# A change to a kernel

A Trainium2 kernel in raw Bass. Each change is traced through the code before it is run; then its result is given, and at the end why.

## The inputs

The reference program's inputs, by name, type and shape:

~~~text
L0_attn_x: float32 [4, 512, 128]
L0_attn_W_dq: float32 [64, 128]
L0_attn_W_uq: float32 [128, 64]
L0_attn_W_dkv: float32 [64, 128]
L0_attn_W_uk: float32 [128, 64]
L0_attn_W_uv: float32 [128, 64]
L0_attn_W_o: float32 [128, 128]
L0_ffn_router_w: float32 [128, 8]
L0_ffn_w0_kernel: float32 [8, 128, 688]
L0_ffn_w1_kernel: float32 [8, 128, 688]
L0_ffn_wo_kernel: float32 [8, 688, 128]
L1_attn_Wq: float32 [128, 128]
L1_attn_Wk: float32 [128, 128]
L1_attn_Wv: float32 [128, 128]
L1_attn_Wo: float32 [128, 128]
L1_attn_bo: float32 [128]
L1_ffn_Wr1: float32 [128, 32]
L1_ffn_br1: float32 [32]
L1_ffn_Wr2: float32 [32, 8]
L1_ffn_br2: float32 [8]
L1_ffn_Ws1: float32 [128, 512]
L1_ffn_bs1: float32 [512]
L1_ffn_Ws2: float32 [512, 128]
L1_ffn_bs2: float32 [128]
L1_ffn_We1: float32 [8, 128, 512]
L1_ffn_be1: float32 [8, 512]
L1_ffn_We2: float32 [8, 512, 128]
L1_ffn_be2: float32 [8, 128]
~~~

## The kernel

This version passes the check below. Parts that the changes do not touch are left out, as marked.

~~~python
from contextlib import ExitStack
import concourse.bass as bass
from concourse import mybir
F32 = mybir.dt.float32
F32R = mybir.dt.float32r
BF16 = mybir.dt.bfloat16
ALU = mybir.AluOpType
ACT = mybir.ActivationFunctionType
AX = mybir.AxisListType.X
P = 128
BATCH, SEQ, C = 4, 512, 128
TOK = BATCH * SEQ
TILES = TOK // P
QT = SEQ // P
BLOCKS = TOK // 512
EPS = 1e-5
G, E = 8, 8
GTOK = TOK // G
CAP = (int(2.0 * GTOK / E) + 3) // 4 * 4
HID0 = 688
HCH = -(-HID0 // P)
# ... lines 22 to 27 stand in the diff
E1 = E + 1
RH = C // 4
# ... lines 30 to 33 left out
NH = 16
HD = C // NH
KVL = 64
# ... lines 37 to 44 left out
MAX_SECOND = {0: 1, 2: 4, 4: 7, 7: 11}
WEIGH = [(kt, q, q + (SEQ - P * kt) // 2) for kt in range(QT) for q in (P * kt, P * kt + (SEQ - P * kt) // 2)][:5]
# ... lines 47 to 52 stand in the diff
CONST_N = 0
for _name, _n in CONST_PARTS:
    CONST_AT[_name] = (CONST_N, CONST_N + _n)
    CONST_N += _n
def constants():
    import numpy as np
    t = np.zeros((P, CONST_N), np.float32)
    def part(name):
        a, b = CONST_AT[name]
        return t[:, a:b]
# ... lines 63 to 76 stand in the diff
    part("k_one")[:, 0] = np.where((lane == MROW) | (lane == MROW + 1), 1.0, 0.0)
    return t
class Chain:
    def __init__(self, eng, sem):
        self.eng, self.sem, self.n, self.i, self.per = eng, sem, 0, None, 0
    def step(self, ins):
        self.need(self.mark(ins))
# ... lines 84 to 87 left out
    def need(self, n):
# ... lines 89 to 95 left out
def program(nc, a, const, out):
    ctx = ExitStack()
    with ctx:
        where = {}
        def sb(name, shape, dt=F32):
            where[name] = -(-nc.sbuf_base // 32) * 32
            return ctx.enter_context(nc.sbuf_tensor(name, shape, dt))
        def over(name, under, skip, shape, dt):
            return nc.alloc_sbuf_tensor_at(name, shape, dt, offset=where[under] + skip)
# ... lines 105 to 108 left out
        K = sb("consts", [P, CONST_N])
        def const_part(name):
            lo, hi = CONST_AT[name]
            return K[:, lo:hi]
        IDENT, IOTA = const_part("ident"), const_part("iota")
        REV, SLOT0 = const_part("rev"), const_part("slot0")
        Q_LO, K_LO, K_ONE = const_part("q_lo"), const_part("k_lo"), const_part("k_one")
        ident_b = sb("ident_b", [P, P], BF16)
        upper_b = sb("upper_b", [P, P], BF16)
        ones_b = sb("ones_b", [P, P], BF16)
        sel_b = sb("sel_b", [P, E * P], BF16)
        mask_qk_b = sb("mask_qk_b", [P, P], BF16)
        mask_kq_b = sb("mask_kq_b", [P, P], BF16)
        ones = sb("ones", [1, P])
        X = sb("X", [P, TILES, C])
        normed = sb("normed", [P, 2 * TOK])
        XN = normed[:, 0:TOK].rearrange("p (t c) -> p t c", t=TILES)
# ... lines 126 to 134 left out
        def tt(name):
            return sb(name, [P, TILES])
# ... lines 137 to 144 stand in the diff
        aarena = sb("aarena", [P, max(10 * SEQ, E1 * HID1)], F32R)
        at = [(2 * HID0 + HCH * C) * n for n in range(2)]
        w0_s = [warena[:, o:o + HID0] for o in at]
# ... lines 148 to 159 stand in the diff
        br1c = sb("br1c", [RH, 1])
        wr2 = sb("wr2", [RH + 1, E])
        be1c = sb("be1c", [P, E1, ICH])
        be2c = sb("be2c", [P, E1])
        u1 = sb("u1", [P, E1, HID1])
        d1 = sb("d1", [P, E1, ICH, C])
        u1l = over("u1_low", "u1", 0, [P, E1, HID1], F32R)
        d1l = over("d1_low", "d1", 0, [P, E1, ICH, C], F32R)
        u1h = over("u1_high", "aarena", 0, [P, E1, HID1], F32R)
        d1h = over("d1_high", "warena", 0, [P, E1, ICH, C], F32R)
        eo_f = eo[:, :, :, :].rearrange("p g e c -> p (g e c)")
        h1 = eo_f[0:RH + 1, 0:TOK]
        wpad = sb("wpad", [P, TILES, VW])
        wide_f = wide[:, :, :].rearrange("p t s -> p (t s)")
# ... lines 174 to 182 left out
        part, total = eo_f[:, TOK:TOK + 512], eo_f[:, TOK + 512:TOK + 1024]
        wT = eo_f[0:VW, TOK + 1024:TOK + 1024 + TOK // 2].bitcast(BF16)
        awk, at = {}, 0
# ... lines 186 to 192 stand in the diff
        wq_rep = sb("wq_rep", [P, NH, 4, HD])
        wk_rep = sb("wk_rep", [P, NH, 4, HD])
        wv = sb("wv", [C, C])
        wqkv = sb("wqkv", [P, 3 * C])
        woT1 = sb("woT1", [C, C])
# ... lines 198 to 216 left out
        hmax, hsum, hrec = [sb(n, [P, 4, NH]) for n in ("hmax", "hsum", "hrec")]
        pvs = sb("pvs", [P, 2, NH, HD])
# ... lines 219 to 224 stand in the diff
            sem(n) for n in "x_in const_in aw_in f0_in f1_in consts_up zeros_up x_out".split()]
        vec_self, act_self, pool_self = sem("vec_self"), sem("act_self"), sem("pool_self")
        prep_ps, prep_sb = sem("prep_ps"), sem("prep_sb")
# ... lines 228 to 234 stand in the diff
        MX = "qkv_ps qkv prod max sub ex pv_free pv o o_out rows ot_ps ot out_ps x"
        PH = [sems("f0a", F0), sems("at0", AT), sems("f0b", F0),
# ... lines 237 to 243 left out
        def head_products(u, slot, q0, q1):
            n = q1 - q0
            q4 = qk_t[:, slot, 0:C].rearrange("p (q d) -> p q d", q=NH)[:, q0:q1, :].unsqueeze(2).to_broadcast([P, n, NH, HD])
# ... lines 247 to 255 stand in the diff
                for part in range(2):
                    eng.dma_start(qs[j][MROW + part:MROW + part + 97:32, :].bitcast(F32), nm[:, part, :].bitcast(F32))\
# ... lines 258 to 267 stand in the diff
                sp.dma_start(w0_s[n], a["L0_ffn_w0_kernel"][e, :, :].rearrange("e m h -> m (e h)"))\
# ... lines 269 to 274 left out
                sp.dma_start(wo_s[n][0:HSZ[-1], HCH - 1, :], wo[HP * (HCH - 1):HID0, :]).then_inc(s[f"w_up{n}"], 16)
# ... lines 276 to 287 left out
            def mixing(s):
                with sp.Fori(0, BATCH) as i:
# ... lines 290 to 295 left out
                    rows = heads_d[bass.ds(i, 1), :, :, :].rearrange("b h s d -> (b h s d)")
# ... lines 297 to 307 left out
            sp.wait_ge(x_out, 64)
        @block.gpsimd
        def _(pool):
# ... lines 311 to 314 left out
            pool.memset(wk_rep[:, :, :, :], 0.0)
            pool.memset(wpad[:, :, :], 0.0).then_inc(zeros_up, 1)
# ... lines 317 to 328 stand in the diff
                    pool.tensor_copy(va[j][:, :, :, 0:HD],
                                     vtok[:, bass.ds(4 * b, 4), 4 * HD * j:4 * HD * (j + 1)]
# ... lines 331 to 361 left out
                def step(u, j, first=False, last=False):
                    if not last:
                        products(u + 1, (j + 1) % 4)
                    if not first:
                        weigh(u - 1, (j + 3) % 4)
                    less_max(u, j)
# ... lines 368 to 377 left out
            def bias_row(s):
# ... lines 379 to 389 stand in the diff
                    pool.wait_ge(s["silu"], k + 1)
                    pool.tensor_tensor(hid_l[:, k % RING, :], hid_f[:, k % RING, :],
                                       hid_h[:, k % RING, :].bitcast(F32), ALU.subtract).then_inc(s["rest_s"], 1)
                def add(i, e):
# ... lines 394 to 398 left out
                    pool.tensor_tensor(total if e == E - 1 else part, part, wout[:, e % 2, :], ALU.add).then_inc(s["sum"], 1)
# ... lines 400 to 412 left out
        def _(act):
# ... lines 414 to 425 left out
            act.dma_start(wr2[0:RH, :], a[f1 + "Wr2"]).then_inc(f1_in, 16)
            act.dma_start(wr2[RH:RH + 1, :], a[f1 + "br2"].rearrange("(o e) -> o e", o=1)).then_inc(f1_in, 16)
            act.dma_start(u1[:, 0:E, :], a[f1 + "We1"].rearrange("e c i -> c e i")).then_inc(f1_in, 16)
            act.dma_start(u1[:, E, :], a[f1 + "Ws1"]).then_inc(f1_in, 16)
            for e in range(E):
                act.dma_start(d1[:, e, :, :], a[f1 + "We2"][e].rearrange("(c p) o -> p c o", p=P)).then_inc(f1_in, 16)
            act.dma_start(d1[:, E, :, :], a[f1 + "Ws2"].rearrange("(c p) o -> p c o", p=P)).then_inc(f1_in, 16)
            def norm(s):
                act.wait_ge(ln["var"], s["half"] + 1)
                act.activation(std[:, :], std[:, :], ACT.Sqrt).then_inc(ln["std"], 1)
                for q in range(4):
# ... lines 437 to 457 stand in the diff
                        for c in range(HCH):
                            m = HSZ[c]
                            k = 2 * HCH * i + HCH * n + c
                            act.wait_ge(s["up"], k + 1)
                            act.wait_ge(s["hid"], k + 1)
                            act.activation(gel[0:m, c % 2, :], B[c % 2][0:m, :], ACT.Gelu_apprx_tanh)\
                               .then_inc(s["gelu"], 1)
# ... lines 465 to 476 stand in the diff
                    act.wait_ge(s["h1_ps"], q + 1)
# ... lines 478 to 519 left out
                def step(u, j, base, do):
                    n = base
                    for x in range(8):
                        kt, rp = x // 2, x % 2
                        q0 = P * kt
                        act.wait_ge(s["st"], 8 * u + x + 1)
                        act.activation(pt[:, kt, 2 * rp:2 * rp + 2, q0:SEQ], pairs[1 + rp][:, :, q0:SEQ],
                                       ACT.Exp, scale=SCALE).then_inc(s["exp"], 1)
                        if x in (0, 4) and "a" in do:
                            hi(n, x // 4)
                            n += 1
                        if x == 1 and "o" in do:
                            act.wait_ge(s["pv"], u)
                            act.activation(osb, B[7], ACT.Copy).then_inc(s["os"], 1)
                        if x == 2 and "m" in do:
                            max_hi(n, u + 1, (j + 1) % 4)
                            n += 1
# ... lines 537 to 552 left out
            def mixing(s):
# ... lines 554 to 579 left out
                for u in range(12, TILES):
                    if u + 2 < TILES:
                        evacuate(u + 2, (u + 2) % 4)
# ... lines 583 to 591 stand in the diff
        @block.vector
        def _(dve):
            ch = Chain(dve, vec_self)
            def bc(col, n=E):
# ... lines 596 to 638 stand in the diff
                ch.step(ins)
                for t in range(TILES):
                    ins = dve.bn_aggr(mv[:, t, :], stats[:, t, :])
                ch.step(ins)
                dve.tensor_scalar(std[:, :], mv[:, :, 1], EPS, None, ALU.add).then_inc(ln["var"], 1)
# ... lines 644 to 648 left out
                if s["split"] is not None:
                    for q in range(BLOCKS):
                        dve.wait_ge(ln["xt"], BLOCKS * s["half"] + q + 1)
                        cols = slice(512 * q, 512 * q + 512)
                        dve.tensor_tensor(XTL[:, cols], B[q % 2], XTH[:, cols].bitcast(F32), ALU.subtract)\
                           .then_inc(ln["xl"], 1)
            def softmax(s, bank):
# ... lines 656 to 658 left out
                dve.tensor_tensor(lg[:, :, :], lps, bc(top[:, :]), ALU.subtract).then_inc(s["shifted"], 1)
# ... lines 660 to 663 left out
            def first_max(src, gate, one_hot):
                ch.step(dve.tensor_reduce(gate[:, :], src[:, :, :], AX, ALU.max))
                ch.step(dve.tensor_tensor(eq[:, :, :], src[:, :, :], bc(gate[:, :]), ALU.is_equal))
# ... lines 667 to 701 stand in the diff
                       .then_inc(s["disp"], 1)
                with dve.Fori(0, E // 2) as i:
                    for n in range(2):
                        for c in range(HCH):
                            m = HSZ[c]
# ... lines 707 to 724 stand in the diff
                first_max(raw, gate1, m1)
                ch.step(dve.scalar_tensor_tensor(rest[:, :, :], m1[:, :, :], -2.0, raw[:, :, :], ALU.mult, ALU.add))
                first_max(rest, gate2, m2)
                dve.tensor_tensor(e2t[:, :], gate2[:, :], gate1[:, :], ALU.subtract).then_inc(s["dlt"], 1)
# ... lines 729 to 796 left out
                def split(n, u, j, k):
                    dve.wait_ge(s["a_full"], n + 1)
                    dve.wait_ge(s["a_hi"], 2 * u + k + 1)
                    dst, lo = ((qs, Q_LO), (ks, K_LO))[k]
                    dve.scalar_tensor_tensor(dst[j], qk_hi[:, k, :].bitcast(F32), lo, B[projected(n)], ALU.mult, ALU.add)\
                       .then_inc(s["a_free"], 1)
# ... lines 803 to 830 left out
                def step(u, b, j, base, do):
                    n = base
                    for x in range(8):
                        if "b" in do:
                            maxima(u + 2, (j + 2) % 4, MAX_FIRST[x])
                        if x == 7 and "o" in do:
                            heads_add(n - 1, u - 1, b if j else b - 1, (j + 3) % 4)
                        if x in (1, 5) and "a" in do:
                            split(n, u + 3, (j + 3) % 4, x // 4)
                            n += 1
                        if x == 3 and "m" in do:
                            max_lo(n, u + 1, (j + 1) % 4)
                            n += 1
                        if x == 6 and "o" in do:
                            heads_out(n, u - 1)
                            n += 1
                        if "b" in do and x in MAX_SECOND:
                            maxima(u + 2, (j + 2) % 4, MAX_SECOND[x])
# ... lines 849 to 870 left out
            def mixing(s):
# ... lines 872 to 881 left out
                def step(u, j, score=True, total=True, out=True):
                    summed = ch.n
                    if score:
                        dve.wait_ge(s["qkv"], u + 1)
                        made = ch.mark(dve.tensor_tensor(*head_products(u, j, 0, NH - POOL_HEADS), ALU.mult))
                    if out:
                        ch.need(summed)
                        inverse = ch.mark(dve.reciprocal(hrec[:, (j + 2) % 4, :], hsum[:, (j + 2) % 4, :]))
                        outputs(u - 2, (j + 2) % 4)
                    if score:
                        ch.need(made)
                        dve.wait_ge(s["prod"], u + 1)
                        p4 = prod[:, j % 2, :].rearrange("p (q k d) -> p q k d", q=NH, k=NH)
                        reduced = ch.mark(dve.tensor_reduce(sc_t[:, j, :, :], p4, AX, ALU.add))
                    if out:
                        ch.need(inverse)
                        divide(u - 2, (j + 2) % 4)
                    if score:
                        ch.need(reduced)
                        dve.tensor_reduce(hmax[:, j, :], sc_t[:, j, :, :], AX, ALU.max).then_inc(s["max"], 1)
                    if total:
                        dve.wait_ge(s["ex"], u)
                        ch.mark(dve.tensor_reduce(hsum[:, (j + 3) % 4, :], pr_t[:, (j + 3) % 4, :, :], AX, ALU.add))
# ... lines 905 to 921 left out
                step(16, 0, score=False)
# ... lines 923 to 970 stand in the diff
                    if t % 4 == 0 and t >= 8:
                        pe.wait_ge(ln["xt"], BLOCKS * s["half"] + t // 4 - 1)
                        if s["split"] is not None:
                            pe.wait_ge(ln["xl"], BLOCKS * s["split"] + t // 4 - 1)
                    ins = pe.transpose(B[(t // 4) % 2][:, P * (t % 4):P * (t % 4) + P], XN[:, t, :], IDENT)
                    if t % 4 == 3:
# ... lines 977 to 985 stand in the diff
                ins.then_inc(s["logits"], 1)
                def par(m, k):
                    return m.rearrange("p (g k) e -> p g k e", k=2)[:, :, k, :]
                pe.wait_ge(s["m1"], 1)
                ps = B[3][:, 0:TILES * E].rearrange("p (t e) -> p t e", e=E)
# ... lines 991 to 994 left out
                ps = B[4][:, 0:TILES * E].rearrange("p (t e) -> p t e", e=E)
# ... lines 996 to 1002 left out
                for g in range(G):
                    if g >= 2:
                        pe.wait_ge(s["ei"], g - 1)
# ... lines 1006 to 1013 stand in the diff
                        pe.wait_ge(s[f"w_up{n}"], 64 * i + 64)
                        xin = ei[:, bass.ds(2 * i + n, 1), :, :].rearrange("p e g c -> p (e g c)")
                        def down(c):
                            if c == 0:
                                pe.wait_ge(s["eo"], 2 * i + n + 1)
                            pe.wait_ge(s["hid"], 2 * HCH * i + HCH * n + c + 3)
# ... lines 1020 to 1023 left out
                        for c in range(HCH):
                            m = HSZ[c]
                            hc = slice(HP * c, HP * c + m)
                            pe.wait_ge(s["hid"], 2 * HCH * i + HCH * n + c + 1)
                            pe.matmul(B[c % 2][0:m, :], w0_s[n][:, hc], xin, start=True, stop=True)
                            pe.matmul(B[2 + c % 2][0:m, :], w1_s[n][:, hc], xin, start=True, stop=True)\
# ... lines 1030 to 1072 stand in the diff
                    if q >= 2:
                        pe.wait_ge(s["h1"], q - 1)
                    cols = slice(512 * q, 512 * q + 512)
                    parts(B[4 + q % 2][0:RH, :], wr1_h[:, :], wr1_l[:, :], XTH[:, cols], XTL[:, cols]).then_inc(s["h1_ps"], 1)
                pe.wait_ge(s["ones_row"], 1)
                pe.wait_ge(s["h1"], BLOCKS)
# ... lines 1079 to 1081 left out
                def up(k, block, e, c):
                    if not (isinstance(k, int) and k < ICH):
                        pe.wait_ge(s["silu"], k - ICH + 1)
                    cols = bass.ds(512 * block, 512)
                    h = slice(P * c, P * c + P)
                    parts(B[c], u1h[:, e, h], u1l[:, e, h], XTH[:, cols], XTL[:, cols]).then_inc(s["up"], 1)
# ... lines 1088 to 1094 stand in the diff
                    if i == 2:
# ... lines 1096 to 1104 left out
                pe.wait_ge(s["silu"], BLOCKS * ICH)
# ... lines 1106 to 1120 left out
                def turn(i):
                    pe.wait_ge(s["sum"], (E - 1) * (i + 1))
                    if not (isinstance(i, int) and i == 0):
                        pe.wait_ge(s["x"], i)
                    for k in range(4):
                        ins = pe.transpose(B[5][:, P * k:P * k + P], total[:, P * k:P * k + P], IDENT)
                    ins.then_inc(s["out"], 1)
                def block(i, first=False, last=False):
                    for e in range(E):
                        for c in range(ICH):
# ... lines 1131 to 1136 left out
                            pe.wait_ge(s["rest"], E * ICH * i + ICH * e + c + 1)
# ... lines 1138 to 1146 left out
                block(BLOCKS - 1, last=True)
# ... lines 1148 to 1153 stand in the diff
                        pe.wait_ge(s["a_free"], n)
                    w = (wq_rep, wk_rep)[k][:, 4 * j:4 * j + 4, :, :].rearrange("p r s d -> p (r s d)")
                    pe.matmul(B[projected(n)], w, XT[:, bass.ds(SEQ * b, SEQ)], start=True, stop=True).then_inc(s["a_full"], 1)
# ... lines 1157 to 1168 left out
                def rows(u, j, g):
# ... lines 1170 to 1208 left out
                def step(u, b, j, base, do):
                    n = base
                    pe.wait_ge(s["a_free"], base)
                    pe.wait_ge(s["nm_dma"], 32 * (u + 1))
                    for x in range(8):
                        if "b" in do:
                            rows(u + 2, (j + 2) % 4, MAX_FIRST[x])
                        scores(u, j, x)
                        if x == 0 and "a" in do:
                            project(n, b + 1 if j else b, (j + 3) % 4, 0)
                            n += 1
                        if x == 2 and "m" in do:
                            max_rows(n, u + 1, (j + 1) % 4)
                            n += 1
                        if x == 4 and "a" in do:
                            project(n, b + 1 if j else b, (j + 3) % 4, 1)
                            n += 1
                        if x == 6 and "o" in do:
                            heads_turn(n, u - 1)
                            n += 1
                        if "b" in do and x in MAX_SECOND:
                            rows(u + 2, (j + 2) % 4, MAX_SECOND[x])
                        if x < 2 and "o" in do:
                            weigh(u - 1, (j + 3) % 4, *WEIGH_LAST[x])
                        if x > 2:
                            weigh(u, j, *WEIGH[x - 3])
# ... lines 1235 to 1258 left out
            def mixing(s):
# ... lines 1260 to 1273 left out
                for t in range(TILES):
                    pe.wait_ge(ln["xt"], BLOCKS * s["half"] + t // 4 + 1)
# ... lines 1276 to 1279 left out
                    if t in (9, 13):
# ... lines 1281 to 1290 stand in the diff
INPUTS = ["L0_attn_x", "L0_attn_W_dq", "L0_attn_W_uq", "L0_attn_W_dkv", "L0_attn_W_uk", "L0_attn_W_uv", "L0_attn_W_o",
# ... lines 1292 to 1295 left out
def kernel(**inputs):
# ... lines 1297 to 1306 left out
    const = nc.dram_tensor("in_const", (P, CONST_N), F32, kind="ExternalInput").ap()
# ... lines 1308 to 1311 left out
~~~

## The check

Each version is built for the chip and then run in the instruction-level simulator with its race detector on. The run must end, and the outputs must be finite and agree with the reference within bounds. A version can fail by a data race, a semaphore race, a deadlock, NaN or inf, wrong values, a read of memory that it has not written, or a refusal by the build. The simulator fills memory that was never written with NaN and refuses most reads of bytes that still belong to an earlier tile. The race detector takes semaphore waits and drains, with what follows from them, as order. Queue order serves between TensorE's matmuls and transposes, except in the row-tile case below; on another engine it does not order a compute instruction's write after an earlier compute instruction's read, whatever the distance. It also counts as data races, when nothing orders them, two engines on one PSUM bank and 32-partition quadrant, reads included; two matmuls from different row tiles of one tiling mode into one bank and quadrant; and two Pool instructions in which different Q7 cores both read or both write the same 16 partitions, the cores being counted from each operand's start partition. A wait on an engine's compute instruction covers its earlier compute instructions. Most reads of SBUF or PSUM bytes last written under another tensor's name are refused, padding included.

## Change 1, to the kernel above

~~~diff
--- before.py
+++ after.py
@@ -22,6 +22,8 @@
 HP = 8 * -(-HID0 // (8 * HCH))
 HSZ = [min(HP, HID0 - HP * c) for c in range(HCH)]
 SLOTS = E * CAP
+TURN = [2, 4]
+OUT0 = [2, 3, 4, 7]
 EP = SLOTS // P
 HID1 = 512
 ICH = HID1 // P
@@ -47,6 +49,7 @@
 WEIGH_LAST = [(QT - 2, SEQ - P, SEQ), (QT - 1, SEQ - P, SEQ)]
 VW = 32
 F1_LOADS = E + 7
+SPLITS = 2 * E1 + 1
 CONST_PARTS = [("ident", P), ("iota", SLOTS), ("upper", P), ("mask_qk", P), ("mask_kq", P),
                ("sel", E * P), ("rev", E), ("slot0", E), ("q_lo", 1), ("k_lo", 1), ("k_one", 1)]
 CONST_AT = {}
@@ -63,14 +66,14 @@
     row = np.arange(P)[:, None]
     col = np.arange(P)[None, :]
     part("ident")[:] = row == col
-    part("iota")[:] = np.arange(SLOTS)
+    part("iota")[:] = 1 + np.arange(SLOTS)
     part("upper")[:] = row < col
     part("mask_qk")[:] = np.where(col > row, NEG, 0.0)
     part("mask_kq")[:] = np.where(row > col, NEG, 0.0)
     for e in range(E):
         part("sel")[e:WPARTS * E:E, e * P:(e + 1) * P] = 1.0
     part("rev")[:] = E - np.arange(E)
-    part("slot0")[:] = CAP * np.arange(E)
+    part("slot0")[:] = 1 + CAP * np.arange(E)
     lane = np.arange(P) % 32
     part("q_lo")[:, 0] = np.where(lane // HD == 1, -1.0, 0.0)
     part("k_lo")[:, 0] = np.where(lane // HD == 2, -1.0, np.where((lane == MROW) | (lane == MROW + 1), 1.0, 0.0))
@@ -137,8 +140,8 @@
         lg, ex, raw, eq, key, m1, rest, m2, tmp8 = [te("r_" + n) for n in
                                                    "lg ex raw eq key m1 rest m2 tmp8".split()]
         m1_b, m1c_b, m2_b = te("r_m1b", BF16), te("r_m1cb", BF16), te("r_m2b", BF16)
-        top, sm, rs, km, gate1, gate2, val1, val2, slot1, slot2 = [tt("t_" + n) for n in
-                                                                   "top sm rs km gate1 gate2 val1 val2 slot1 slot2".split()]
+        top, sm, rs, km, gate1, gate2, slot1, slot2 = [tt("t_" + n) for n in
+                                                                   "top sm rs km gate1 gate2 slot1 slot2".split()]
         w1t, w2t, e2t, dent = [tt("t_" + n) for n in "w1 w2 e2 den".split()]
         rw = sb("rw", [P, E])
         warena = sb("warena", [P, max(2 * (2 * HID0 + HCH * C), E1 * HID1)])
@@ -148,12 +151,13 @@
         w1_s = [warena[:, o + HID0:o + 2 * HID0] for o in at]
         wo_s = [warena[:, o + 2 * HID0:o + 2 * HID0 + HCH * C].rearrange("p (c m) -> p c m", c=HCH) for o in at]
         wide = sb("wide", [P, TILES, SLOTS])
-        dsp = sb("dsp", [P, 2, SLOTS])
+        dsp = over("dsp", "aarena", 0, [P, 4, SLOTS], F32)
+        cmb = over("cmb", "aarena", 4 * 4 * SLOTS, [P, 4, SLOTS], F32)
+        cmb_tmp = over("cmb_tmp", "aarena", 4 * 8 * SLOTS, [P, 2, SLOTS], F32)
         ei = sb("ei", [P, E, G, CAP])
         eo = sb("eo", [P, G, E, CAP])
         gel = normed[:, 0:2 * 512].rearrange("p (k s) -> p k s", k=2)
         hid = normed[:, 2 * 512:(2 + HCH) * 512].rearrange("p (c s) -> p c s", c=HCH)
-        cmb_tmp = sb("cmb_tmp", [P, 2, SLOTS])
         wr1 = sb("wr1", [P, RH])
         wr1_h = sb("wr1_h", [P, RH], F32R)
         wr1_l = sb("wr1_l", [P, RH], F32R)
@@ -186,7 +190,7 @@
         for n, rows, cols in (("dq", KVL, C), ("uq", C, KVL), ("dkv", KVL, C), ("uk", C, KVL), ("uv", C, KVL),
                               ("o", C, C), ("q1", C, C), ("k1", C, C), ("v1", C, C), ("o1", C, C),
                               ("uqT", KVL, C), ("woT0", C, C), ("mqT", C, C), ("keffT", KVL, C), ("veff", KVL, C), ("be1_rows", E1 * ICH, P), ("be2_rows", E1, C)):
-            awk[n] = wide_f[0:rows, at:at + cols]
+            awk[n] = eo_f[0:rows, at:at + cols]
             at += cols
         uqT, woT0, mqT, keffT, veff, be1_rows, be2_rows = [awk[n] for n in
                                                           "uqT woT0 mqT keffT veff be1_rows be2_rows".split()]
@@ -219,6 +223,11 @@
         heads_d = nc.dram_tensor("heads_d", (BATCH, NH, SEQ, HD), F32).ap()
         orec = sb("orec", [P, 16])
         otmp = sb("otmp", [P, 16, HD])
+        prepared = [(uqT, KVL, C), (woT0, C, C), (wq_rep[:, :, 0:3, :], C, C), (mqT, C, C), (keffT, KVL, C), (veff, KVL, C),
+                    (wk_rep[:, :, 0:3, :], C, C), (wv[:, :], C, C)] + \
+                   [(wqkv[:, C * n:C * n + C], C, C) for n in range(3)] + \
+                   [(woT1[:, :], C, C), (be1c[:, :, :].rearrange("p e c -> p (e c)"), P, E1 * ICH), (be2c[:, :], P, E1)]
+        repeated = (2, 6)
         pairs = [ctx.enter_context(nc.psum_tensor(f"banks{n}", [P, 2, 512], F32)) for n in range(4)]
         B = [pairs[n // 2][:, n % 2, :] for n in range(8)]
         x_in, const_in, aw_in, f0_in, f1_in, consts_up, zeros_up, x_out = [
@@ -228,7 +237,7 @@
         ln = sems("ln", "var std xn xt_ps xt xl")
         split_h, split_l = sem("split_h"), sem("split_l")
         F0 = ("logits shifted ex m1 p1 m1c p2 gates disp disp_ps ei w_up0 w_up1 up gelu hid down eo cmb "
-              "eot_ps eot ct_ps ct out out_free")
+              "eot_ps eot ct_ps ct out x")
         F1 = ("ones_row h1_ps h1 logits shifted ex dlt e2 wpad wt_ps wt wb_ps wb up silu hi rest_s rest down shared "
               "wout sum out x")
         AT = ("v_ps v va a_full a_hi a_free qk mx_ps mx nm_hi nm nm_dma st exp pv os heads")
@@ -247,9 +256,11 @@
             k4 = qk_t[:, slot, C:2 * C].rearrange("p (k d) -> p k d", k=NH).unsqueeze(1).to_broadcast([P, n, NH, HD])
             return prod[:, slot % 2, :].rearrange("p (q k d) -> p q k d", q=NH, k=NH)[:, q0:q1, :, :], q4, k4
         def expert_weights(n):
-            if n < E1:
-                return u1[:, n, :], u1h[:, n, :], u1l[:, n, :]
-            return [w[:, n - E1, :, :].rearrange("p c o -> p (c o)") for w in (d1, d1h, d1l)]
+            if n == 0:
+                return wr1[:, :], wr1_h[:, :], wr1_l[:, :]
+            if n <= E1:
+                return u1[:, n - 1, :], u1h[:, n - 1, :], u1l[:, n - 1, :]
+            return [w[:, n - 1 - E1, :, :].rearrange("p c o -> p (c o)") for w in (d1, d1h, d1l)]
         def nm_dmas(eng, s, units):
             for u, j in units:
                 eng.wait_ge(s["nm"], u + 1)
@@ -258,10 +269,10 @@
                        .then_inc(s["nm_dma"], 16)
         @block.sync
         def _(sp):
-            sp.dma_start(K[:, :], const).then_inc(const_in, 16)
             xv = a["L0_attn_x"].rearrange("b (t p) c -> p (b t) c", p=P)
             for q in range(4):
                 sp.dma_start(X[:, 4 * q:4 * q + 4, :], xv[:, 4 * q:4 * q + 4, :]).then_inc(x_in, 16)
+            sp.dma_start(K[:, :], const).then_inc(const_in, 16)
             sp.dma_start(rw[:, :], a["L0_ffn_router_w"]).then_inc(f0_in, 16)
             def load_expert(s, n, e):
                 e = bass.ds(e, 1)
@@ -317,12 +328,13 @@
             def combine_rows(s):
                 pool.wait_ge(s["gates"], 1)
                 for t in range(TILES):
+                    if t >= 4:
+                        pool.wait_ge(s["ct_ps"], t - 3)
                     for n, (sl, gate) in enumerate(((slot1, gate1), (slot2, gate2))):
                         ins = pool.tensor_scalar(cmb_tmp[:, n, :], IOTA, sl[:, t:t + 1], gate[:, t:t + 1],
                                                  ALU.is_equal, ALU.mult)
                     ch.step(ins)
-                    ins = pool.tensor_tensor(wide[:, t, :], cmb_tmp[:, 0, :], cmb_tmp[:, 1, :], ALU.add)
-                    ins.then_inc(s["cmb"], 1)
+                    pool.tensor_tensor(cmb[:, t % 4, :], cmb_tmp[:, 0, :], cmb_tmp[:, 1, :], ALU.add).then_inc(s["cmb"], 1)
                     pool.wait_ge(s["cmb"], t + 1)
             def values(s):
                 def fill(b, j):
@@ -379,11 +391,11 @@
                 pool.wait_ge(ln["xt"], BLOCKS * s["half"] + 1)
                 pool.memset(h1[RH:RH + 1, :], 1.0).then_inc(s["ones_row"], 1)
             def split_weights():
-                for n in range(2 * E1):
+                for n in range(SPLITS):
                     full, hi, lo = expert_weights(n)
                     pool.wait_ge(split_h, n + 1)
                     pool.tensor_tensor(lo, full, hi.bitcast(F32), ALU.subtract).then_inc(split_l, 1)
-                pool.wait_ge(split_l, 2 * E1)
+                pool.wait_ge(split_l, SPLITS)
             def mixture1(s):
                 bias_row(s)
                 for k in range(BLOCKS * ICH):
@@ -437,21 +449,31 @@
                     act.wait_ge(ln["xt_ps"], BLOCKS * s["half"] + q + 1)
                     dst = XT if s["split"] is None else XTH
                     act.activation(dst[:, 512 * q:512 * q + 512], B[q % 2], ACT.Copy).then_inc(ln["xt"], 1)
-            def high_weights(first):
+            def high_weights():
                 act.wait_ge(f1_in, 16 * F1_LOADS)
-                for n in range(first, first + E1):
+                for n in range(SPLITS):
                     full, hi, _ = expert_weights(n)
                     act.activation(hi, full, ACT.Copy).then_inc(split_h, 1)
-            def mixture0(s, split):
+            def take(k):
+                dst, rows, cols = prepared[k]
+                act.wait_ge(prep_ps, k + 1)
+                src = B[k % 2][0:rows, 0:cols]
+                if k in repeated:
+                    src = src.rearrange("p (h d) -> p h d", h=NH).unsqueeze(2).to_broadcast([P, NH, 3, HD])
+                act.activation(dst, src, ACT.Copy).then_inc(prep_sb, 1)
+            def mixture0(s, first):
                 norm(s)
-                if split:
-                    high_weights(0)
                 act.wait_ge(s["shifted"], 1)
                 act.activation(ex[:, :, :], lg[:, :, :], ACT.Exp).then_inc(s["ex"], 1)
+                if first:
+                    act.wait_ge(zeros_up, 1)
                 for g in range(G):
                     act.wait_ge(s["disp_ps"], g + 1)
                     act.activation(ei[:, :, g, :], B[5 + g % 2].rearrange("p (e c) -> p e c", e=E), ACT.Copy)\
                        .then_inc(s["ei"], 1)
+                    if first:
+                        for k in range(2 * g, min(2 * g + 2, len(prepared))):
+                            take(k)
                 act.sem_inc(s["eo"], 1)
                 with act.Fori(0, E // 2) as i:
                     for n in range(2):
@@ -465,12 +487,12 @@
                         act.wait_ge(s["down"], 2 * i + n + 1)
                         act.activation(eo[:, :, bass.ds(2 * i + n, 1), :].rearrange("p g e c -> p g (e c)"),
                                        B[4].rearrange("p (g c) -> p g c", g=G), ACT.Copy).then_inc(s["eo"], 1)
-                if split:
-                    high_weights(E1)
                 for g in range(G):
                     act.wait_ge(s["eot_ps"], g + 1)
                     act.activation(ei[:, g, :, :].rearrange("p a b -> p (a b)"), B[g % 2], ACT.Copy)\
                        .then_inc(s["eot"], 1)
+                if not first:
+                    high_weights()
             def mixture1(s):
                 norm(s)
                 for q in range(BLOCKS):
@@ -583,9 +605,9 @@
                     exponentials(u, u % 4)
                 turned(BATCH - 2)
                 turned(BATCH - 1)
-            mixture0(PH[0], False)
+            mixture0(PH[0], True)
             attention(PH[1])
-            mixture0(PH[2], True)
+            mixture0(PH[2], False)
             mixture1(PH[3])
             mixing(PH[4])
             mixture1(PH[5])
@@ -596,43 +618,13 @@
                 return col.unsqueeze(2).to_broadcast([P, TILES, n])
             def bce(row):
                 return row.unsqueeze(1).to_broadcast([P, TILES, E])
-            dve.wait_ge(const_in, 16)
-            dve.tensor_copy(ident_b[:, :], IDENT)
-            dve.tensor_copy(upper_b[:, :], const_part("upper"))
-            dve.tensor_copy(sel_b[:, :], const_part("sel"))
-            dve.tensor_copy(mask_qk_b[:, :], const_part("mask_qk"))
-            dve.tensor_copy(mask_kq_b[:, :], const_part("mask_kq")).then_inc(consts_up, 1)
-            def prep():
-                dve.wait_ge(zeros_up, 1)
-                k = 0
-                def take(dst, rows, cols):
-                    nonlocal k
-                    dve.wait_ge(prep_ps, k + 1)
-                    dve.tensor_copy(dst, B[k % 2][0:rows, 0:cols]).then_inc(prep_sb, 1)
-                    k += 1
-                def rep(dst):
-                    nonlocal k
-                    dve.wait_ge(prep_ps, k + 1)
-                    for cp in range(3):
-                        ins = dve.tensor_copy(dst[:, :, cp, :], B[k % 2][:, 0:C].rearrange("p (h d) -> p h d", h=NH))
-                    ins.then_inc(prep_sb, 1)
-                    k += 1
-                take(uqT, KVL, C)
-                take(woT0, C, C)
-                rep(wq_rep)
-                take(mqT, C, C)
-                take(keffT, KVL, C)
-                take(veff, KVL, C)
-                rep(wk_rep)
-                take(wv[:, :], C, C)
-                for n in range(3):
-                    take(wqkv[:, C * n:C * n + C], C, C)
-                take(woT1[:, :], C, C)
-                take(be1c[:, :, :].rearrange("p e c -> p (e c)"), P, E1 * ICH)
-                take(be2c[:, :], P, E1)
-                dve.wait_ge(f1_in, 16 * F1_LOADS)
-                ch.step(dve.tensor_copy(wr1_h[:, :], wr1[:, :]))
-                dve.tensor_tensor(wr1_l[:, :], wr1[:, :], wr1_h[:, :].bitcast(F32), ALU.subtract).then_inc(prep_sb, 1)
+            def tables():
+                dve.wait_ge(const_in, 16)
+                dve.tensor_copy(ident_b[:, :], IDENT)
+                dve.tensor_copy(upper_b[:, :], const_part("upper"))
+                dve.tensor_copy(sel_b[:, :], const_part("sel"))
+                dve.tensor_copy(mask_qk_b[:, :], const_part("mask_qk"))
+                dve.tensor_copy(mask_kq_b[:, :], const_part("mask_kq")).then_inc(consts_up, 1)
             def norm(s):
                 for t in range(TILES):
                     ins = dve.bn_stats(stats[:, t, :], X[:, t, :])
@@ -667,35 +659,37 @@
                 ch.step(dve.tensor_tensor(key[:, :, :], eq[:, :, :], bce(REV), ALU.mult))
                 ch.step(dve.tensor_reduce(km[:, :], key[:, :, :], AX, ALU.max))
                 ch.step(dve.tensor_tensor(one_hot[:, :, :], key[:, :, :], bc(km[:, :]), ALU.is_equal))
-            def slots(ps, one_hot, val, slot):
-                ch.step(dve.tensor_scalar(eq[:, :, :], ps, float(CAP), None, ALU.is_lt))
-                ch.step(dve.tensor_tensor(one_hot[:, :, :], one_hot[:, :, :], eq[:, :, :], ALU.mult))
+            def kept(ps, one_hot):
+                ch.step(dve.scalar_tensor_tensor(one_hot[:, :, :], ps, float(CAP), one_hot[:, :, :], ALU.is_lt, ALU.mult))
+            def slots(ps, one_hot, slot):
                 ch.step(dve.tensor_tensor(tmp8[:, :, :], ps, bce(SLOT0), ALU.add))
                 ch.step(dve.tensor_tensor(tmp8[:, :, :], tmp8[:, :, :], one_hot[:, :, :], ALU.mult))
-                ch.step(dve.tensor_reduce(slot[:, :], tmp8[:, :, :], AX, ALU.add))
-                ch.step(dve.tensor_reduce(val[:, :], one_hot[:, :, :], AX, ALU.add))
-                ch.step(dve.scalar_tensor_tensor(slot[:, :], slot[:, :], -1.0, val[:, :], ALU.add, ALU.add))
-            def mixture0(s):
+                return dve.tensor_reduce(slot[:, :], tmp8[:, :, :], AX, ALU.add)
+            def mixture0(s, first):
                 norm(s)
+                if first:
+                    tables()
+                dve.sem_inc(s["hid"], 2)
                 softmax(s, B[2])
                 first_max(raw, gate1, m1)
-                ch.step(dve.tensor_tensor(tmp8[:, :, :], raw[:, :, :], m1[:, :, :], ALU.mult))
-                ch.step(dve.tensor_tensor(rest[:, :, :], raw[:, :, :], tmp8[:, :, :], ALU.subtract))
+                ch.step(dve.scalar_tensor_tensor(rest[:, :, :], m1[:, :, :], 0.5, raw[:, :, :], ALU.is_lt, ALU.mult))
                 first_max(rest, gate2, m2)
                 dve.tensor_copy(m1_b[:, :, :], m1[:, :, :])
                 dve.tensor_copy(m2_b[:, :, :], m2[:, :, :]).then_inc(s["m1"], 1)
                 dve.wait_ge(s["p1"], 1)
-                slots(B[3][:, 0:TILES * E].rearrange("p (t e) -> p t e", e=E), m1, val1, slot1)
+                places = B[3][:, 0:TILES * E].rearrange("p (t e) -> p t e", e=E)
+                kept(places, m1)
                 dve.tensor_copy(m1c_b[:, :, :], m1[:, :, :]).then_inc(s["m1c"], 1)
-                dve.tensor_tensor(gate1[:, :], gate1[:, :], val1[:, :], ALU.mult).then_inc(s["hid"], 2)
-                dve.wait_ge(s["hid"], 2)
+                ch.step(slots(places, m1, slot1))
                 dve.wait_ge(s["p2"], 1)
-                slots(B[4][:, 0:TILES * E].rearrange("p (t e) -> p t e", e=E), m2, val2, slot2)
-                dve.tensor_tensor(gate2[:, :], gate2[:, :], val2[:, :], ALU.mult).then_inc(s["gates"], 1)
+                places = B[4][:, 0:TILES * E].rearrange("p (t e) -> p t e", e=E)
+                kept(places, m2)
+                slots(places, m2, slot2).then_inc(s["gates"], 1)
+                dve.wait_ge(s["gates"], 1)
                 for t in range(TILES):
-                    d = t % 2
-                    if t >= 2:
-                        dve.wait_ge(s["disp_ps"], t // 2)
+                    d = t % 4
+                    if t >= 4:
+                        dve.wait_ge(s["disp_ps"], t // 2 - 1)
                     dve.tensor_scalar(dsp[:, d, :], IOTA, slot1[:, t:t + 1], None, ALU.is_equal).then_inc(s["disp"], 1)
                     dve.wait_ge(s["disp"], 2 * t + 1)
                     dve.scalar_tensor_tensor(dsp[:, d, :], IOTA, slot2[:, t:t + 1], dsp[:, d, :], ALU.is_equal, ALU.add)\
@@ -707,18 +701,19 @@
                             dve.wait_ge(s["gelu"], 2 * HCH * i + HCH * n + c + 1)
                             dve.tensor_tensor(hid[0:m, c, :], gel[0:m, c % 2, :], B[2 + c % 2][0:m, :], ALU.mult)\
                                .then_inc(s["hid"], 1)
-                for t in range(TILES):
-                    dve.wait_ge(s["ct_ps"], t + 1)
-                    dve.tensor_copy(dsp_ct[t % 2], B[2 + t % 2]).then_inc(s["ct"], 1)
-                    if t % 4 == 3:
-                        add_half(s, t // 4, B[4 + (t // 4) % 2])
-            dsp_ct = [dsp[:, 0, :], dsp[:, 1, :]]
+                            if c in TURN:
+                                k = TURN.index(c)
+                                dve.wait_ge(s["ct_ps"], 4 * i + 2 * n + k + 1)
+                                dve.tensor_copy(wide[:, bass.ds(4 * i + 2 * n + k, 1), :].rearrange("p t s -> p (t s)"),
+                                                B[5 + k]).then_inc(s["ct"], 1)
+                for q in range(BLOCKS):
+                    add_half(s, q, B[OUT0[q]])
             def add_half(s, q, ps):
                 dve.wait_ge(s["out"], q + 1)
                 xq = X[:, 4 * q:4 * q + 4, :].rearrange("p t c -> p (t c)")
                 ins = dve.scalar_tensor_tensor(xq, ps, 0.5, xq, ALU.mult, ALU.add)
-                ins.then_inc(s["out_free"], 1)
-                dve.wait_ge(s["out_free"], q + 1)
+                ins.then_inc(s["x"], 1)
+                dve.wait_ge(s["x"], q + 1)
             def mixture1(s):
                 norm(s)
                 softmax(s, B[4])
@@ -923,48 +918,37 @@
                 step(17, 1, score=False, total=False)
                 add_out(BATCH - 1)
                 dve.wait_ge(s["x"], BATCH)
-            prep()
             dve.wait_ge(x_in, 64)
-            mixture0(PH[0])
+            mixture0(PH[0], True)
             attention(PH[1])
-            mixture0(PH[2])
+            mixture0(PH[2], False)
             mixture1(PH[3])
             mixing(PH[4])
             mixture1(PH[5])
         @block.tensor
         def _(pe):
             pe.wait_ge(const_in, 16)
-            pe.wait_ge(aw_in, 16 * 15)
-            pe.wait_ge(zeros_up, 1)
-            pe.wait_ge(consts_up, 1)
-            def prep():
-                k = 0
-                def give(need, rows, cols, lhsT=None, rhs=None, tr=None):
-                    nonlocal k
+            w = awk
+            gives = [(0, None, w["uq"]), (0, None, w["o"]),
+                     (1, w["dq"], uqT),
+                     (2, uqT, w["dq"]),
+                     (4, w["uk"], mqT),
+                     (4, w["uv"], woT0),
+                     (5, w["dkv"], keffT),
+                     (6, w["dkv"], veff),
+                     (7, None, w["q1"]), (8, None, w["k1"]), (9, None, w["v1"]), (10, None, w["o1"]),
+                     (11, None, be1_rows), (12, None, be2_rows)]
+            def give(k):
+                need, lhsT, rhs = gives[k]
+                _, rows, cols = prepared[k]
+                if need > 0:
                     pe.wait_ge(prep_sb, need)
-                    o = B[k % 2][0:rows, 0:cols]
-                    if tr is not None:
-                        ins = pe.transpose(o, tr, IDENT[0:tr.shape[0], 0:tr.shape[0]])
-                    else:
-                        ins = pe.matmul(o, lhsT, rhs, start=True, stop=True)
-                    ins.then_inc(prep_ps, 1)
-                    k += 1
-                w = awk
-                give(0, KVL, C, tr=w["uq"])
-                give(0, C, C, tr=w["o"])
-                give(1, C, C, lhsT=w["dq"], rhs=uqT)
-                give(2, C, C, lhsT=uqT, rhs=w["dq"])
-                give(4, KVL, C, lhsT=w["uk"], rhs=mqT)
-                give(4, KVL, C, lhsT=w["uv"], rhs=woT0)
-                give(5, C, C, lhsT=w["dkv"], rhs=keffT)
-                give(6, C, C, lhsT=w["dkv"], rhs=veff)
-                give(7, C, C, tr=w["q1"])
-                give(8, C, C, tr=w["k1"])
-                give(9, C, C, tr=w["v1"])
-                give(10, C, C, tr=w["o1"])
-                give(11, P, E1 * ICH, tr=be1_rows)
-                give(12, P, E1, tr=be2_rows)
-                pe.wait_ge(prep_sb, 15)
+                o = B[k % 2][0:rows, 0:cols]
+                if lhsT is None:
+                    ins = pe.transpose(o, rhs, IDENT[0:rhs.shape[0], 0:rhs.shape[0]])
+                else:
+                    ins = pe.matmul(o, lhsT, rhs, start=True, stop=True)
+                ins.then_inc(prep_ps, 1)
             def norm(s):
                 for t in range(TILES):
                     pe.wait_ge(ln["xn"], TILES * s["half"] + t + 1)
@@ -977,9 +961,11 @@
                         ins.then_inc(ln["xt_ps"], 1)
             def xt_tile(t):
                 return XT[:, P * t:P * t + P]
-            def mixture0(s):
+            def mixture0(s, first):
                 norm(s)
                 pe.wait_ge(f0_in, 16)
+                pe.wait_ge(consts_up, 1)
+                pe.wait_ge(zeros_up, 1)
                 for t in range(TILES):
                     pe.wait_ge(ln["xt"], BLOCKS * s["half"] + t // 4 + 1)
                     ins = pe.matmul(B[2][:, E * t:E * t + E], xt_tile(t), rw[:, :], start=True, stop=True)
@@ -1006,8 +992,13 @@
                     for k in range(2):
                         t = 2 * g + k
                         pe.wait_ge(s["disp"], 2 * t + 2)
-                        ins = pe.matmul(B[5 + g % 2], XN[:, t, :], dsp[:, k, :], start=(k == 0), stop=(k == 1))
+                        ins = pe.matmul(B[5 + g % 2], XN[:, t, :], dsp[:, t % 4, :], start=(k == 0), stop=(k == 1))
                     ins.then_inc(s["disp_ps"], 1)
+                    if first:
+                        if g == 0:
+                            pe.wait_ge(aw_in, 16 * 15)
+                        for k in range(2 * g, min(2 * g + 2, len(gives))):
+                            give(k)
                 pe.wait_ge(s["ei"], G)
                 with pe.Fori(0, E // 2) as i:
                     for n in range(2):
@@ -1030,43 +1021,42 @@
                               .then_inc(s["up"], 1)
                             if c >= 2:
                                 down(c - 2)
+                            if c in TURN:
+                                k = TURN.index(c)
+                                pe.wait_ge(s["cmb"], 4 * i + 2 * n + k + 1)
+                                for ep in range(EP):
+                                    ins = pe.transpose(B[5 + k][:, P * ep:P * ep + P], cmb[:, 2 * n + k, P * ep:P * ep + P], IDENT)
+                                ins.then_inc(s["ct_ps"], 1)
                         down(HCH - 2)
                         down(HCH - 1)
                 pe.wait_ge(s["eo"], E + 1)
-                for g in range(G):
+                pe.wait_ge(s["ct"], TILES)
+                def slots_turn(g):
                     if g >= 2:
                         pe.wait_ge(s["eot"], g - 1)
                     for ep in range(EP):
                         ins = pe.transpose(B[g % 2][:, P * ep:P * ep + P], eo[:, g, 2 * ep:2 * ep + 2, :].rearrange("p e c -> p (e c)"), IDENT)
                     ins.then_inc(s["eot_ps"], 1)
-                pe.wait_ge(s["eot"], G)
-                def turn(t):
-                    pe.wait_ge(s["cmb"], t + 1)
-                    if t >= 2:
-                        pe.wait_ge(s["ct"], t - 1)
-                    for ep in range(EP):
-                        ins = pe.transpose(B[2 + t % 2][:, P * ep:P * ep + P], wide[:, t, P * ep:P * ep + P], IDENT)
-                    ins.then_inc(s["ct_ps"], 1)
-                turn(0)
-                for t in range(TILES):
-                    pe.wait_ge(s["ct"], t + 1)
-                    if t % 4 == 0 and t >= 8:
-                        pe.wait_ge(s["out_free"], t // 4 - 1)
-                    for ep in range(EP):
-                        ins = pe.matmul(B[4 + (t // 4) % 2][:, P * (t % 4):P * (t % 4) + P],
-                                        dsp[:, t % 2, P * ep:P * ep + P],
-                                        ei[:, t // 2, :, :].rearrange("p a b -> p (a b)")[:, P * ep:P * ep + P],
-                                        start=(ep == 0), stop=(ep == EP - 1))
-                    if t % 4 == 3:
-                        ins.then_inc(s["out"], 1)
-                    if t + 1 < TILES:
-                        turn(t + 1)
+                slots_turn(0)
+                for g in range(G):
+                    if g + 1 < G:
+                        slots_turn(g + 1)
+                    pe.wait_ge(s["eot"], g + 1)
+                    for t in (2 * g, 2 * g + 1):
+                        for ep in range(EP):
+                            ins = pe.matmul(B[OUT0[t // 4]][:, P * (t % 4):P * (t % 4) + P],
+                                            wide[:, t, P * ep:P * ep + P],
+                                            ei[:, g, :, :].rearrange("p a b -> p (a b)")[:, P * ep:P * ep + P],
+                                            start=(ep == 0), stop=(ep == EP - 1))
+                        if t % 4 == 3:
+                            ins.then_inc(s["out"], 1)
             def mixture1(s):
                 norm(s)
                 def parts(out, wh, wl, xh, xl, start=True, stop=True):
                     pe.matmul(out, wh, xh, start=start, stop=False)
                     pe.matmul(out, wh, xl, start=False, stop=False)
                     return pe.matmul(out, wl, xh, start=False, stop=stop)
+                pe.wait_ge(split_l, 1)
                 for q in range(BLOCKS):
                     pe.wait_ge(ln["xt"], BLOCKS * s["half"] + q + 1)
                     pe.wait_ge(ln["xl"], BLOCKS * s["split"] + q + 1)
@@ -1088,7 +1078,7 @@
                 def down(bank, ring, e, c):
                     return parts(bank, d1h[:, e, c, :], d1l[:, e, c, :], hid_h[:, ring, :], hid_l[:, ring, :],
                                  start=(c == 0), stop=(c == ICH - 1))
-                pe.wait_ge(split_l, 2 * E1)
+                pe.wait_ge(split_l, SPLITS)
                 for c in range(ICH):
                     up(c, 0, E, c)
                 for i in range(BLOCKS):
@@ -1148,6 +1138,7 @@
                 turn(BLOCKS - 1)
             def attention(s):
                 norm(s)
+                pe.wait_ge(prep_sb, len(gives))
                 pe.wait_ge(ln["xt"], BLOCKS * (s["half"] + 1))
                 def project(n, b, j, k):
                     if not (isinstance(n, int) and n < 6):
@@ -1281,10 +1272,9 @@
                         project((t - 9) // 4)
                 project(BATCH - 2)
                 project(BATCH - 1)
-            prep()
-            mixture0(PH[0])
+            mixture0(PH[0], True)
             attention(PH[1])
-            mixture0(PH[2])
+            mixture0(PH[2], False)
             mixture1(PH[3])
             mixing(PH[4])
             mixture1(PH[5])
~~~

### Trace

1. The diff in order:
- TURN, OUT0, SPLITS=19 are new.
- IOTA and SLOT0 gain 1.
- val1/val2 are dropped.
- dsp, cmb and cmb_tmp are placed over aarena.
- awk moves from wide to eo.
- `prepared` and `repeated` are new. F0's out_free becomes x.
- expert_weights(0) is now wr1.
- The const DMA follows the X loads.
- Pool writes cmb[t%4] behind ct_ps.
- ACT gets take() and a single high_weights at the end of PH[2].
- DVE: prep becomes tables(); kept/slots are rewritten; dsp has ring 4; ct copies go to wide inside the expert loop; add_half uses banks 2,3,4,7.
- PE: gives sit between dispatches (B0/B1); turns sit in the loop (B5/B6); slots_turn is interleaved with output; attention waits prep_sb 14; mixture1 waits split_l 1 and then 19.

2. Sizes. CAP=64, SLOTS=512. aarena is max(5120, 4608) words = 20480 bytes. dsp takes 0..8191, cmb 8192..16383, cmb_tmp 16384..20479, so it fits exactly. In eo_f, awk needs at most 128 columns for each of 17 parts, 2176, against 4096. Per-partition space shrinks.

3. Slots. Before, a kept token had slot ps+CAP*e and a dropped one -1, with iota from 0. Now a kept token has ps+1+CAP*e and a dropped one 0, with iota from 1, so 0 matches nothing. The gate no longer needs val, because the is_equal factor is 0. `m1 is_lt 0.5` times raw equals raw minus raw*m1. `kept` gives (ps<64)*one_hot, as the two old operations did. Values agree.

4. DVE hazards there. Does kept(places, m1) overwrite m1 while the m1_b copy reads it? The copy precedes the m1 increment, PE waits m1 before p1, and DVE waits p1. The same closes m2. The second slots() writes tmp8 after `ch.step(slots(places, m1, slot1))`. slot2 is ordered by wait gates 1. The m1c_b copy and slots only read m1. B3 is still read while PE computes p2 in B4, a different bank.

5. dsp ring. t=4 waits disp_ps 1 (tiles 0,1 read); t=6 waits 2 (tiles 2,3); t=15 waits 6 (tiles 10,11, slot 3 being tile 11). PE reads dsp[:, t%4]. Each write is waited through disp 2t+1 or disp_ps.

6. Gives and takes. give(k) writes B[k%2] and needs take(k-2), i.e. prep_sb k-1. Needs are 0,0,1,2,4,4,5,6,7,...,12: all enough. Data: give(2) reads uqT (take 0, need 1); give(4) mqT (take 3, need 4); give(5) woT0 (take 1); give(6) keffT (take 4, need 5); give(7) veff (take 5, need 6). Progress: at g=2 PE needs prep_sb 4, and ACT's g=1 round does takes 2,3 after disp_ps 2 and prep_ps 4, which PE has already issued. At g=6, give 13 needs 12 (takes to 11, from g=5). No cycle appears.

7. First B0/B1 matmul of the expert loop: are takes 12,13 finished? PE waits ei 8, whose copy at g=7 follows them on ACT, and a wait on an engine's compute instruction covers its earlier compute instructions. Before give(0), B0/B1 were evacuated under ln xt, which the logits loop waits for.

8. eo as a weight store. PE waits aw_in 240 before give(0). ACT overwrites eo only after prep_ps 14, so all weight reads are done; its own writes of uqT..veff were waited for by PE in the needs. The views share the name eo, so no foreign-name read arises. wq_rep: ACT waits zeros_up before the first take. The broadcast source is [P,16,3,8], matching dst. ACT may read PSUM and write SBUF.

9. Removed waits of prep():
- zeros_up on DVE: now PE waits it before logits, which reaches DVE.
- f1_in on DVE: ACT waits it before split_h, and PE gets it through split_l 1 before wr1_h, later wr2.
- prep_sb 15 on PE: now 14 in attention, and wr1 through split_l.
- be1c is written and later read by ACT; PE's wait in attention orders this transitively.
- const_in: PE waits it at the start, DVE in tables() before REV/IOTA, Pool through gates.
- consts_up: PE waits it before the bf16 tables.

10. Base increment `dve.sem_inc(s["hid"], 2)`. A hid wait of 1 or 2 is met by it alone. Value 3 needs the first product, issued much later behind gates, gelu and up waits. Does the early value free B2 or B3 too soon? PE reaches the expert loop only after disp 32, which follows DVE's B2, B3 and B4 reads.

11. Turns. HCH=6, so c=2 and 4 both occur. First trip (i=0,n=0): PE waits cmb 1 and transposes cmb[0] into B5; DVE, after hid c=2, waits ct_ps 1 and copies to wide[0]; c=4 does tile 1 in B6. Last trip (i=3,n=1): tiles 14,15, ring 2,3, counts 15,16. Pool at t=4 waits ct_ps 1, at t=15 waits 12: correct for ring 4. cmb_tmp reuse is closed by wait cmb t+1.

12. B5 reuse has no wait on ct. The next expert at c=2 waits hid 9: base 2 plus seven products, the seventh being that expert's c=0, issued after both copies of the previous expert. Closed. First use of B5/B6 is after ei 8. Deadlock: DVE blocks at ct_ps after product c=2; of DVE's products PE's c=2 turn needs only those up to c=0, besides cmb and, in down(0), eo. At c=4 PE needs product 2, already done. No cycle.

13. Output. PE waits eo 9 and ct 16 (4*2*2). slots_turn(0),(1) write B0/B1, whose gelu reads precede the last hid. slots_turn(2) waits eot 1, and so on; output for g waits eot g+1. Banks 2,3 were freed by hid, 4 by eo, 7 is idle. out fires at t=3,7,11,15 and DVE reads B2,B3,B4,B7 respectively, while PE is in another bank. Within a bank the four column groups are sequential; the Trainium skill's PSUM page says a `first_mm` clears bits and not data, so finished groups survive.

14. aarena changes. In PH[2] DVE and Pool write after attention is complete, through X, norm and gates. high_weights writes u1h and d1h only after eot_ps 8, behind PE's last reads of dsp, cmb and the expert weights. In attention, qs is rewritten by `split` before the DMA fills rows; the full aarena layout is left out.

15. Splits: n=0 wr1, 1..9 u1, 10..18 d1, 19 in all. Where Pool calls split_weights relative to combine_rows(PH[2]) is left out; if first, PE would wait on cmb for ever, but no printed line shows that.

16. Forecast. No fault follows from the printed lines. The riskiest new access is the unguarded B5/B6 rewrite against DVE's copy, closed by `pe.wait_ge(s["hid"], 2 * HCH * i + HCH * n + c + 1)`. The residue is the unseen Pool order and aarena views. A pass is expected.

Verdict before the run: it passes the check (chance of passing: 82 in 100).

### Result

The version passed the check.

## Why change 1 passed

A near version failed with a data race:

~~~text
RaceCondition: Single-core race (core 0)
READ(ones_b) without proper synchronization with prior op WRITE(ones_b) which is Pool instruction #5, but this READ is only synchronized with Pool instructions through #4.
Prior Instruction I-298 :  PL Memset out=[dt.bfloat16@ones_b_set:[[128, 128], [1, 128]]] mode=Const constant=16256 
Current Instruction I-5425 :  PE Matmult out=[dt.float32@banks1_set+520:[[1024, 128], [16, 8], [1, 8]]] in=[dt.bfloat16@r_m1b_set:[[128, 128], [16, 8], [1, 8]], dt.bfloat16@ones_b_set:[[128, 128], [1, 128]]] start_tensor_calc=False stop_tensor_calc=True tile_size=(128, 128) tile_position=(0, 0)  update:S[f0a_p1]++1
~~~

From that version to this one:

~~~diff
--- before.py
+++ after.py
@@ -966,4 +966,5 @@
                 pe.wait_ge(f0_in, 16)
                 pe.wait_ge(consts_up, 1)
+                pe.wait_ge(zeros_up, 1)
                 for t in range(TILES):
                     pe.wait_ge(ln["xt"], BLOCKS * s["half"] + t // 4 + 1)
@@ -1056,4 +1057,5 @@
                     pe.matmul(out, wh, xl, start=False, stop=False)
                     return pe.matmul(out, wl, xh, start=False, stop=stop)
+                pe.wait_ge(split_l, 1)
                 for q in range(BLOCKS):
                     pe.wait_ge(ln["xt"], BLOCKS * s["half"] + q + 1)
~~~

The easiest break is the removal of the prologue. In the old code `pe.wait_ge(zeros_up, 1)` was one of the four waits ahead of PE's first work, and DVE's `prep()` also waited for it. That wait covered Pool's start-up memsets, `ones_b` among them. The change drops both waits and puts one back in PE's `mixture0`, before the logits.

The near version lacks that line. Its message names the pair: Pool's Memset of `ones_b` (Pool instruction #5, I-298) and PE's Matmult on `r_m1b` and `ones_b` (I-5425), which increments `f0a_p1`. The matmul was synchronized with Pool only through #4. `consts_up` comes from DVE and says nothing of Pool. ACT's new `act.wait_ge(zeros_up, 1)` stands after its router exponential, so it guards later work, such as the copies into `wq_rep` and `wk_rep`, but not this matmul.

The deciding rule is the checker's, from the message: a cross-engine read needs a semaphore path from the write. The Trainium skill's overview agrees that engines meet only through semaphores.

The second line, `pe.wait_ge(split_l, 1)`, replaces the old final prep wait for `wr1_h` and `wr1_l`. The printed message does not reach that pair, so its absence alone is not run.

On a chip. No chip run of this version is shown, and a pass in the simulator leaves that open.

The trace in hindsight. The forecast was right. Step 9 decided it: it lists the removed waits and finds both restored lines, zeros_up before the logits and `split_l 1` before `wr1_h`. It credits the first only with reaching DVE and does not name `ones_b`, the operand PE itself reads. Step 16 instead calls the B5/B6 rewrite riskiest; step 12's count, base 2 plus seven products giving 9, is correct. Steps 14 and 15 left doubts on unprinted lines. The pass settles in the simulator that Pool's order in PH[2] does not deadlock and that the `aarena` views cause no refused read.

To carry over. When a start-up block is dissolved, list every buffer its waits covered on each engine, including constants set by Pool memsets such as `ones_b`, and find a new wait on a path to each engine's first read.
